# A change to a kernel

A Trainium2 kernel in raw Bass. Each change is traced through the code before it is run; then its result is given, and at the end why.

## The inputs

From the reference program:

~~~python
kernel_name = 'mk_decoder_postln_d2_seqx_r8_49f7e9'
~~~

The reference program's inputs, by name, type and shape:

~~~text
x: float32 [8, 56, 256]
ctx_2048: float32 [8, 1500, 256]
mask_BxS2_ik0: int32 [8, 1500]
L0_attn_Wq: float32 [256, 2048]
L0_attn_bq: float32 [2048]
L0_attn_Wk: float32 [256, 2048]
L0_attn_bk: float32 [2048]
L0_attn_Wv: float32 [256, 2048]
L0_attn_bv: float32 [2048]
L0_attn_Wo: float32 [2048, 256]
L0_attn_bo: float32 [256]
L0_xattn_Wq: float32 [256, 256]
L0_xattn_bq: float32 [256]
L0_xattn_Wkv: float32 [256, 512]
L0_xattn_bkv: float32 [512]
L0_xattn_Wp: float32 [256, 256]
L0_xattn_bp: float32 [256]
L0_ffn_w1: float32 [256, 256]
L0_ffn_w3: float32 [256, 256]
L0_ffn_w2: float32 [256, 256]
L0_ffn_wr: float32 [8, 256]
L1_attn_Wq: float32 [256, 256]
L1_attn_bq: float32 [256]
L1_attn_Wk: float32 [256, 256]
L1_attn_bk: float32 [256]
L1_attn_Wv: float32 [256, 256]
L1_attn_bv: float32 [256]
L1_attn_Wo: float32 [256, 256]
L1_attn_bo: float32 [256]
L1_xattn_Wq: float32 [256, 256]
L1_xattn_bq: float32 [256]
L1_xattn_Wk: float32 [256, 256]
L1_xattn_bk: float32 [256]
L1_xattn_Wv: float32 [256, 256]
L1_xattn_bv: float32 [256]
L1_xattn_Wo: float32 [256, 256]
L1_xattn_bo: float32 [256]
L1_xattn_ln_gamma: float32 [256]
L1_xattn_ln_beta: float32 [256]
L1_xattn_residual_scale: float32 []
L1_ffn_gate_weight: float32 [8, 256]
L1_ffn_gate_up_weights: float32 [8, 352, 256]
L1_ffn_down_weights: float32 [8, 256, 176]
L1_ffn_shared_gate_up: float32 [704, 256]
L1_ffn_shared_down: float32 [256, 352]
~~~

## The kernel

This version passes the check below. Parts that the changes do not touch are left out, as marked.

~~~python
from contextlib import ExitStack
import numpy as np
import concourse.bass as bass
from concourse import mybir
from concourse.alu_op_type import AluOpType as ALU
F32 = mybir.dt.float32
BF16 = mybir.dt.bfloat16
F16 = mybir.dt.float16
I16 = mybir.dt.int16
I32 = mybir.dt.int32
U32 = mybir.dt.uint32
ACT = mybir.ActivationFunctionType
AX = mybir.AxisListType
B, T, D, S = 8, 56, 256, 1500
TOKENS = B * T
TP = 2 * T
TT = TOKENS // TP
C2 = D // 128
# ... lines 19 to 46 left out
MAX_ROW = 32
# ... lines 48 to 65 left out
def linker(engine, sem, before=0):
    done = [before]
    def link(instruction):
        done[0] += 1
        instruction.then_inc(sem, 1)
        engine.wait_ge(sem, done[0])
    return link
# ... lines 73 to 97 stand in the diff
            last = nc.tensor.transpose(out[:, c, t * TP:(t + 1) * TP],
# ... lines 99 to 106 stand in the diff
    for g in range(GROUPS + 3):
        if g < GROUPS:
            p, heads = g // 4, range(4 * (g % 4), 4 * (g % 4) + 4)
            if g >= 2:
# ... lines 111 to 116 left out
        if 2 <= g <= GROUPS + 1:
# ... lines 118 to 121 left out
            for j in range(4):
                last = nc.tensor.transpose(pt[i % 2][0:TP, j * TP:(j + 1) * TP],
                                           k.prob[:, i % 2, j, :], k.ident[0:TP, 0:TP])
# ... lines 125 to 134 left out
def attention_vector(nc, dve, k, s, add_term, sc):
    n = [0]
    def link(ins):
        n[0] += 1
        ins.then_inc(s["t_link"], 1)
        dve.wait_ge(s["t_link"], n[0])
    for g in range(GROUPS + 1):
        if g < GROUPS:
# ... lines 143 to 148 left out
            nc.vector.tensor_reduce(k.row[:, g % 2, 0:4], k.shift[:, g % 2], AX.X, ALU.max, negate=True)\
                .then_inc(s["shifted"], 1)
        if g >= 1:
            i = g - 1
            dve.wait_ge(s["exp_done"], i + 1)
            link(nc.vector.reciprocal(k.row[:, i % 2, 8:12], k.row[:, i % 2, 4:8]))
            if i >= 2:
                dve.wait_ge(s["pT_ready"], i - 1)
            nc.vector.tensor_tensor(k.prob[:, i % 2], k.expo[:, i % 2],
                                    bcast(k.row[:, i % 2, 8:12].unsqueeze(2), [TP, 4, TP]),
                                    ALU.mult).then_inc(s["p_ready"], 1)
def attention_scalar(nc, act, k, s, pt, o, place_output):
    for g in range(GROUPS + 3):
        if g < GROUPS:
# ... lines 163 to 165 left out
            for j in range(4):
                last = nc.scalar.activation(k.expo[:, g % 2, j], k.shift[:, g % 2, j], ACT.Exp,
                                            bias=k.row[:, g % 2, j:j + 1],
                                            accum_out=k.row[:, g % 2, 4 + j:5 + j])
            last.then_inc(s["exp_done"], 1)
        if 2 <= g <= GROUPS + 1:
# ... lines 172 to 175 left out
            nc.scalar.activation(k.probT[:, i % 2], pt[i % 2][0:TP, 0:4 * TP].rearrange(
                "p (j t) -> p j t", j=4), ACT.Copy).then_inc(s["pT_sbuf"], 1)
# ... lines 178 to 181 left out
def attention_buffers(nc, ctx, k):
    buffer = lambda name: ctx.enter_context(nc.sbuf_tensor(f"{name}_{k.phase}", [TP, 2, 4, TP], F32))
    k.shift, k.expo, k.prob, k.probT = buffer("shift"), buffer("expo"), buffer("prob"), buffer("probT")
    k.row = ctx.enter_context(nc.sbuf_tensor(f"row_{k.phase}", [TP, 2, 12], F32))
def layer0_attention(nc, k, d):
    k.phase = "a0"
    with ExitStack() as ctx:
# ... lines 189 to 198 left out
        bo = sb("a0_bo", [TP, D])
# ... lines 200 to 204 left out
        s = k.sems("a0", "kv_w kv_bias kv_split kv_rows x wqk0 wqk1 wqk2 wqk3 wv wo bias qk_ready q_evac k_evac v_ready v_evac idm mask res y q_pair "
# ... lines 206 to 208 left out
        with nc.Block() as block:
            @block.sync
            def _(sp):
                sp.dma_start(k.x_T[:], d["x_T"].rearrange("(c p) n -> p c n", p=128)).then_inc(s["x"], 16)
                for i in range(4):
                    of = slice(i * 4 * DH0, (i + 1) * 4 * DH0)
                    for n, name in enumerate(("a0_Wq", "a0_Wk")):
                        sp.dma_start(w[:, n, :, of], d[name].rearrange("(c p) n -> p c n", p=128)[:, :, of])\
# ... lines 217 to 227 left out
            def _(pool):
                nc.gpsimd.memset(k.ident[:], 0.0).then_inc(s["idm"], 1)
                pool.wait_ge(s["idm"], 1)
                nc.gpsimd.affine_select(out=k.ident[:], in_=k.ident[:], compare_op=ALU.not_equal, fill=1.0,
                                        base=0, pattern=[[-1, 128]], channel_multiplier=1).then_inc(s["idm"], 1)
                pool.wait_ge(s["idm"], 2)
                nc.gpsimd.tensor_copy(k.ident_h[:], k.ident[:]).then_inc(s["idm"], 1)
# ... lines 235 to 245 left out
                for i in range(3):
                    split(nc.gpsimd.tensor_copy(bias_parts[:, i, :], kv_bias))
                    if i < 2:
                        split(nc.gpsimd.tensor_tensor(kv_bias, kv_bias, bias_parts[:, i, :], ALU.subtract))
# ... lines 250 to 259 left out
            def _(pe):
                pe.wait_ge(s["x"], 16)
                for h in range(H):
                    if h % 4 == 0:
                        pe.wait_ge(s[f"wqk{h // 4}"], 32)
                    for n in range(2):
                        if h >= 2:
                            pe.wait_ge(s["k_evac" if n else "q_evac"], h - 1)
                        for c in range(C2):
                            last = nc.tensor.matmul(ps[:, 2 * (h % 2) + n, 0:TOKENS],
                                                    w[:, n, c, h * DH0:(h + 1) * DH0], k.x_T[:, c, :],
# ... lines 271 to 273 left out
                for i in range(TT * 4):
# ... lines 275 to 277 left out
                    for c in range(C2):
                        last = nc.tensor.matmul(ps[0:TP, 4 + i % 2, :], k.x_T[:, c, t * TP:(t + 1) * TP],
# ... lines 280 to 294 left out
                attention_tensor(nc, pe, k, s, score_operands, value_product, sc, pt, o)
                pe.wait_ge(s["wo"], 16)
                pe.wait_ge(s["o_sbuf"], GROUPS)
                for t in range(TT):
# ... lines 299 to 305 stand in the diff
                act.dma_start(bqk[:], d["a0_bqk"]).then_inc(s["bias"], 16)
                act.dma_start(bv[:], d["a0_bv"].partition_broadcast(TP)).then_inc(s["bias"], 16)
                act.dma_start(bo[:], d["a0_bo"].partition_broadcast(TP)).then_inc(s["bias"], 16)
                act.dma_start(k.x_tok[:], d["x"].rearrange("(t p) n -> p t n", p=TP)).then_inc(s["bias"], 16)
                act.wait_ge(s["bias"], 64)
                for h in range(H):
                    act.wait_ge(s["qk_ready"], 2 * h + 1)
                    nc.scalar.activation(q_T[:, :, h], ps[:, 2 * (h % 2), 0:TOKENS], ACT.Identity,
                                         bias=bqk[:, 0, h:h + 1]).then_inc(s["q_evac"], 1)
                def place_output(g, bank):
                    h = 4 * (g % 4)
                    return nc.scalar.activation(
                        o_T[:, h:h + 4, (g // 4) * TP:(g // 4 + 1) * TP],
                        bank[:, 0:4 * TP].rearrange("p (j t) -> p j t", j=4), ACT.Copy)
# ... lines 320 to 322 left out
            def _(dve):
                link = linker(dve, s["res"])
                dve.wait_ge(s["bias"], 64)
                link(nc.vector.tensor_tensor(k.res[:], k.x_tok[:],
                                             bcast(bo[:].unsqueeze(1), [TP, TT, D]), ALU.add))
                for h in range(H):
                    dve.wait_ge(s["qk_ready"], 2 * h + 2)
                    nc.vector.tensor_scalar(k_T[:, h, :], ps[:, 2 * (h % 2) + 1, 0:TOKENS],
                                            bqk[:, 1, h:h + 1], None, ALU.add).then_inc(s["k_evac"], 1)
                for i in range(TT * 4):
                    t, n = i // 4, i % 4
                    dve.wait_ge(s["v_ready"], i + 1)
                    nc.vector.tensor_tensor(v[:, t, n * 512:(n + 1) * 512], ps[0:TP, 4 + i % 2, :],
                                            bv[:, n * 512:(n + 1) * 512], ALU.add).then_inc(s["v_evac"], 1)
                dve.wait_ge(s["mask"], 1)
                def add_term(g, out, scores):
                    return nc.vector.scalar_tensor_tensor(
# ... lines 340 to 347 stand in the diff
        h = 2 * pair + side
        for j, part in enumerate(K_PARTS):
            if part is not None:
                row = 64 * side + 16 * j
                sp.dma_start(k.kx[row:row + 16, pair % 2, at], k.k_parts[part, h * HD:(h + 1) * HD, at])\
# ... lines 353 to 370 left out
    pair, at = divmod(second(T) - BLOCKS - 2, BLOCKS)
    return pair if at == 0 and 0 <= pair < PAIRS - 1 else None
def steps(T):
# ... lines 374 to 383 left out
    if folded_pair(T) is not None:
        yield "fold", folded_pair(T)
def ring_places():
    at, n = {}, 0
# ... lines 388 to 397 left out
def layer0_cross_attention(nc, k, d):
    with ExitStack() as ctx:
# ... lines 400 to 421 left out
        v_max, v_unit = k.sum_all[0:KP, 0:D], k.sum_all[0:KP, D:2 * D]
        v_reduced, v_inv = k.sum_all[0:KP, 2 * D:3 * D], k.sum_all[0:KP, 3 * D:4 * D]
# ... lines 424 to 434 left out
        q_mixed = k.x_T[:].rearrange("p c n -> p (c n)")[:, 0:PAIRS * 64].bitcast(F16)\
# ... lines 436 to 438 left out
        row = sb("c0_row", [128, 3, 7])
# ... lines 440 to 448 left out
        scaled = late(TP, 10048, 1024).rearrange("p (g t a e) -> p g t a e", g=PAIRS, t=TT, a=2)
        inv = late(TP, 11072, PAIRS * TT * 2)
        ctx_rows = late(TP, 11136, 1024).rearrange("p (t n) -> p t n", t=TT)
# ... lines 452 to 459 stand in the diff
        side_k = k_back_all[:, 0:K_SLOTS * C2 * UNIT].rearrange("p (s c n) -> p s c n", s=K_SLOTS, c=C2)
        side_v = halves_all[0:KP, 0:V_SLOTS * 2 * H * (HD + 1)]\
            .rearrange("p (s t h e) -> p s t h e", s=V_SLOTS, t=2, e=HD + 1)
# ... lines 463 to 501 left out
        with nc.Block() as block:
            @block.sync
            def _(sp):
# ... lines 505 to 512 left out
                def max_rows_of_ones(slot):
                    for side in range(2):
                        row = 64 * side + MAX_ROW
                        sp.dma_start(kx[row:row + 16, slot, :].rearrange("p (b n) -> p b n", n=BLOCK),
# ... lines 517 to 538 left out
                def load_queries():
                    sp.wait_ge(cs["q_stored"], 16)
                    for side in range(2):
                        for j, part in enumerate(Q_PARTS):
                            if part is not None:
# ... lines 544 to 576 left out
                def load_projection():
                    sp.wait_ge(cs["v_times"], KT // V_STEP)
                    sp.dma_start(w, d["c0_Wp"].rearrange("(c p) n -> p c n", p=128)).then_inc(s["w"], 16)
                    sp.dma_start(bias, d["c0_bp"].partition_broadcast(TP)).then_inc(s["w"], 16)
# ... lines 581 to 611 left out
            def _(pool):
                nc.gpsimd.memset(ones_row[:], 1.0 / UNSCALE).then_inc(cs["ones_row"], 1)
                nc.gpsimd.memset(fold[:], 0.0).then_inc(s["const"], 1)
                def scale_back(r, u):
                    wait_unit(pool, cs["k_float"], r, u)
                    nc.gpsimd.tensor_tensor(
                        k_back[:, u % 3].rearrange("p j (h e) -> p j h e", e=HD),
                        k_back[:, u % 3].rearrange("p j (h e) -> p j h e", e=HD),
                        bcast(k_scale[:, u % 3, :].rearrange("p (j h) -> p j h", j=2).unsqueeze(3),
                              [KP, 2, H, HD]), ALU.mult).then_inc(cs["k_back"], 1)
                def low(r, u):
                    wait_unit(pool, cs["hi"], r, u)
                    nc.gpsimd.tensor_tensor(halves[:, u % 3, 1], k_back[:, u % 3], halves[:, u % 3, 0],
                                            ALU.subtract).then_inc(cs["lo"], 1)
# ... lines 626 to 632 left out
                for i in range(4):
                    pool.wait_ge(s["const"], i + 1)
                    of = slice((i % 2) * wide, (i % 2 + 1) * wide)
# ... lines 636 to 660 left out
                for n in range(PAIRS * KT):
                    pool.wait_ge(s["exp"], n + 1)
                    nc.gpsimd.tensor_scalar(probs[:, n % SLOTS], expo[:, n % SLOTS], ROUND_AT, 1.0,
                                            ALU.add, ALU.mult).then_inc(s["rounded"], 1)
            @block.tensor
            def _(pe):
                pe.wait_ge(cs["ones"], 1)
                def project(r, u):
# ... lines 669 to 671 left out
                    for kv in range(2):
                        of = slice(kv * D, (kv + 1) * D)
# ... lines 674 to 725 left out
                def first(T, t, a, n):
                    pair, at = divmod(T, BLOCKS)
                    of, q0 = slice(64 * a, 64 * a + 64), 64 * a + t * 128
# ... lines 729 to 787 left out
                def score(n):
# ... lines 789 to 793 left out
                    keys = slice(tile * KP, (tile + 1) * KP)
                    for a in range(2):
                        of = slice(64 * a, 64 * a + 64)
                        last = nc.tensor.matmul(ps[0:KP, 4 + 2 * (n % 2) + a, 0:TOKENS], kx[of, pair % 2, keys],
                                                qx[of, pair, :], start=True, stop=True)
# ... lines 799 to 871 left out
                transpose_rows(nc, k, ps[:, 0:2, 0:TOKENS], ctx_rows).then_inc(s["ctxT"], 1)
                pe.wait_ge(s["ctxT_sb"], 1)
                pe.wait_ge(s["w"], 32)
                for t in range(TT):
# ... lines 876 to 882 stand in the diff
                nc.vector.memset(ones[:], 0.0).then_inc(cs["vlink"], 1)
                dve.wait_ge(cs["vlink"], 1)
                nc.vector.memset(ones[0:3, :], 1.0).then_inc(cs["ones"], 1)
                nc.vector.memset(v_max[:], 0.0).then_inc(cs["vzero"], 1)
# ... lines 887 to 903 left out
                def quantise(r, u):
# ... lines 905 to 911 left out
                    nc.vector.tensor_scalar(k_scale[:, u % 3, :], k_max[:, u % 2, :], SPLIT_SCALE / 127.0,
                                            SPLIT_SCALE * 1e-8, ALU.mult, ALU.max).then_inc(cs["k_scale"], 1)
# ... lines 914 to 918 left out
                    nc.vector.scalar_tensor_tensor(
                        k_steps[:, u % 2].rearrange("p j (h e) -> p j h e", e=HD), heads, SPLIT_SCALE,
                        bcast(k_inv[:].rearrange("p (j h) -> p j h", j=2).unsqueeze(3), [KP, 2, H, HD]),
                        ALU.mult, ALU.mult).then_inc(cs["k_int"], 1)
                def query():
# ... lines 924 to 926 left out
                    link(nc.vector.tensor_tensor(q, q_ps, bcast(q_bias.unsqueeze(1), [TP, TT, D]), ALU.add))
                    link(nc.vector.tensor_reduce(q_max[:, 0, :], q_heads(q), AX.X, ALU.max,
                                                 apply_absolute_value=True))
                    link(nc.vector.tensor_scalar(q_max[:, 1, :], q_max[:, 0, :], 0.25 / 127.0, 1e-8,
                                                 ALU.mult, ALU.max))
                    link(nc.vector.reciprocal(q_max[:, 2, :], q_max[:, 1, :]))
                    link(nc.vector.tensor_scalar(q_max[:, 3, :], q_max[:, 2, :], 0.25, None, ALU.mult))
                    link(nc.vector.tensor_tensor(q_heads(q_steps), q_heads(q), each(3), ALU.mult))
                    link(nc.vector.scalar_tensor_tensor(q_heads(q_back), q_heads(q_steps), SPLIT_SCALE, each(1),
                                                        ALU.mult, ALU.mult))
                    for i in range(2):
                        nc.vector.tensor_copy(q_halves[:, i], (q_back, q)[i]).then_inc(cs["q_halves"], 1)
                        if i < 1:
                            dve.wait_ge(cs["q_halves"], i + 1)
                            link(nc.vector.tensor_tensor(q, q_back, q_halves[:, i], ALU.subtract))
# ... lines 942 to 958 left out
                def cut_maxima(pair, step):
                    if step > 0:
                        dve.wait_ge(s["link"], 6 * pair + step)
                    if step == 0:
                        last = nc.vector.tensor_reduce(row[:, 1, :], top[:, pair % 2], AX.X, ALU.max)
                    elif step == 1:
                        last = nc.vector.tensor_scalar(row[:, 0, :], row[:, 1, :], -UNSCALE, None, ALU.mult)
                    elif step % 2 == 0:
                        last = nc.vector.tensor_copy(row_parts[:, pair % 2, :, step // 2 - 1],
                                                     row[:, step // 2 - 1, :])
# ... lines 969 to 985 left out
                def value_scale():
                    dve.wait_ge(cs["v_reduced"], 1)
                    nc.vector.tensor_scalar(k.v_scale[0:KP, :], v_reduced, 1.0 / 127.0, 1e-8, ALU.mult, ALU.max)\
# ... lines 989 to 991 left out
                def take_side(part):
# ... lines 993 to 1004 left out
                    if kind == 0:
                        if m >= K_SLOTS and half == 0:
                            dve.wait_ge(k_stored[m % K_SLOTS], (m // K_SLOTS) * 16)
                        last = nc.vector.tensor_scalar(side_k[:, m % K_SLOTS, half, :], bank[:, 0:UNIT],
                                                       side_bk[:, half:half + 1], None, ALU.add)
                    else:
                        if m >= V_SLOTS and half == 0:
                            dve.wait_ge(v_stored[m % V_SLOTS], (m // V_SLOTS) * 16)
                        last = nc.vector.tensor_tensor(
                            side_v[:, m % V_SLOTS, half, :, 0:HD],
                            bank[0:KP, 0:D].rearrange("p (h e) -> p h e", e=HD),
                            side_bv[:].rearrange("p (h e) -> p h e", e=HD), ALU.add)
# ... lines 1017 to 1055 left out
                link(nc.vector.tensor_tensor(k.res[:], k.x_tok[:], bcast(bias.unsqueeze(1), [TP, TT, D]),
                                             ALU.add))
                flat = out.rearrange("p g t a e -> p (g t a) e")
                link(nc.vector.reciprocal(inv, flat[:, :, HD]))
                link(nc.vector.tensor_tensor(scaled.rearrange("p g t a e -> p (g t a) e"), flat[:, :, 0:HD],
                                             bcast(inv.unsqueeze(2), [TP, PAIRS * TT * 2, HD]), ALU.mult))
                nc.vector.tensor_tensor(
                    ctx_rows.rearrange("p t (g n) -> p g t n", g=PAIRS),
# ... lines 1064 to 1071 stand in the diff
                    wait_unit(act, cs["kv"], r, u)
                    nc.scalar.activation(v_rows[:, bass.ds(r * (2 * IN_LOOP) + 2 * u, 2), :],
                                         ps[0:KP, 2 * (u % 3) + 1, :].rearrange("p (j n) -> p j n", j=2),
                                         ACT.Copy).then_inc(cs["v_read"], 1)
                def to_float(r, u):
                    wait_unit(act, cs["k_int"], r, u)
                    wait_unit(act, cs["lo"], r, u, 3)
                    nc.scalar.activation(k_back[:, u % 3], k_steps[:, u % 2], ACT.Copy)\
                        .then_inc(cs["k_float"], 1)
                def high(r, u):
                    wait_unit(act, cs["k_back"], r, u)
                    wait_unit(act, cs["kT"], r, u, 3)
                    nc.scalar.activation(halves[:, u % 3, 0], k_back[:, u % 3], ACT.Copy).then_inc(cs["hi"], 1)
                def place_keys(r, u):
                    slot, at = (u // 2) % 3, slice((u % 2) * UNIT, (u % 2 + 1) * UNIT)
# ... lines 1087 to 1089 left out
                    nc.scalar.activation(
                        parts[:, slot, :, :, at].rearrange("p i c (j n) -> p (i c) j n", j=2),
                        turned[:, u % 2, :, :, :, 0:KP].rearrange("p i c j n -> p (i c) j n"),
                        ACT.Copy).then_inc(cs["placed"], 1)
# ... lines 1094 to 1107 left out
                def take_queries():
                    for i in range(2):
                        act.wait_ge(cs["q_turned"], i + 1)
                        nc.scalar.activation(q_halves_T[:, i], q_turned[:, i], ACT.Copy).then_inc(cs["q_out"], 1)
                rounds(act, step, flush)
                def value_steps(i):
# ... lines 1114 to 1116 left out
                    nc.scalar.activation(v_int[:, i % 2], v_rows[:, i * V_STEP:(i + 1) * V_STEP, :], ACT.Copy)\
                        .then_inc(cs["v_int"], 1)
                    act.wait_ge(cs["v_int"], i + 1)
                    nc.scalar.activation(v_steps[:, i * V_STEP:(i + 1) * V_STEP, :], v_int[:, i % 2], ACT.Copy)\
                        .then_inc(cs["v_steps"], 1)
                def take_side_keys(j):
# ... lines 1123 to 1126 left out
                    nc.scalar.activation(side_k[:, m % K_SLOTS, half, :], ps[:, 4 + half, 0:UNIT], ACT.Identity,
                                         bias=side_bk[:, half:half + 1]).then_inc(s["k_taken"], 1)
# ... lines 1129 to 1136 left out
                def take_groups(pair):
# ... lines 1138 to 1140 left out
                    nc.scalar.activation(groups_out[:, pair % 2, :], pv, ACT.Copy).then_inc(s["pv_sb"], 1)
                for n in range(PAIRS * KT):
# ... lines 1143 to 1145 left out
                    nc.scalar.activation(expo[:, n % SLOTS], ps[0:KP, 4 + 2 * (n % 2):6 + 2 * (n % 2), 0:TOKENS],
                                         ACT.Exp, scale=UNSCALE, bias=LN255).then_inc(s["exp"], 1)
# ... lines 1148 to 1151 left out
                nc.scalar.activation(ctx_T, ps[:, 0:2, 0:TOKENS], ACT.Copy).then_inc(s["ctxT_sb"], 1)
                norm_scalar(nc, act, k, s, ps[:, 4:6, 0:TOKENS])
def route_shift(nc, link, k, logits, shifted):
    r = k.route
    link(nc.vector.tensor_reduce(r[:, :, 24], logits, AX.X, ALU.max, negate=True))
    nc.vector.tensor_tensor(r[:, :, 0:8], logits, bcast(r[:, :, 24:25], [TP, TT, E]), ALU.add)\
        .then_inc(shifted, 1)
def route_choose(nc, link, k, gates, normalise, chosen):
# ... lines 1160 to 1164 left out
        last = nc.vector.max(r[:, t, 16:24], r[:, t, 0:8])
    link(last)
    for t in range(TT):
        last = nc.vector.max_index(k.route_at[:, t, :], r[:, t, 16:24], r[:, t, 0:8])
# ... lines 1169 to 1180 left out
    nc.vector.tensor_tensor(gates, gates, r[:, :, 8:16], ALU.add).then_inc(chosen, 1)
def layer0_mlp(nc, k, d):
    with ExitStack() as ctx:
# ... lines 1184 to 1195 left out
        with nc.Block() as block:
# ... lines 1197 to 1254 left out
            def _(dve):
# ... lines 1256 to 1268 left out
                norm_vector(nc, dve, link, k, s, y_sb[:])
def layer1_attention(nc, k, d):
    k.phase = "a1"
    with ExitStack() as ctx:
        sb = lambda n, sh, dt=F32: ctx.enter_context(nc.sbuf_tensor(n, sh, dt))
        w, wo, bqk, bv, bo = k.a1_weights
# ... lines 1275 to 1291 left out
        with nc.Block() as block:
# ... lines 1293 to 1297 left out
            def _(pool):
# ... lines 1299 to 1310 left out
                for h in range(H):
                    nc.gpsimd.tensor_scalar(term[:, h, :], place[:], float(-(T - 1)), float(np.float32(slopes[h])),
                                            ALU.add, ALU.mult).then_inc(s["const"], 1)
# ... lines 1314 to 1322 left out
            def _(pe):
                for n in range(2):
                    for o_ in range(C2):
                        for c in range(C2):
                            last = nc.tensor.matmul(ps[:, 2 * n + o_, 0:TOKENS],
                                                    w[:, n, c, o_ * 128:(o_ + 1) * 128], k.x_T[:, c, :],
                                                    start=(c == 0), stop=(c == C2 - 1))
                    last.then_inc(s["qk"], 1)
                for t in range(TT):
                    for c in range(C2):
                        last = nc.tensor.matmul(v_ps[:, t, :], k.x_T[:, c, t * TP:(t + 1) * TP], w[:, 2, c, :],
# ... lines 1334 to 1345 left out
                pe.wait_ge(s["o_sbuf"], GROUPS)
                transpose_rows(nc, k, ps[:, 0:2, 0:TOKENS], o_rows).then_inc(s["oT"], 1)
                pe.wait_ge(s["oT_sb"], 1)
                for t in range(TT):
# ... lines 1350 to 1356 stand in the diff
                act.wait_ge(s["qk"], 1)
                for c in range(C2):
                    nc.scalar.activation(q_T[:, c, :], ps[:, c, 0:TOKENS], ACT.Identity,
                                         bias=bqk[:, 0, c:c + 1]).then_inc(s["q_sb"], 1)
# ... lines 1361 to 1363 left out
                def place_output(g, bank):
                    h = 4 * (g % 4)
                    return nc.scalar.activation(o_rows[:, g // 4, h * HD:(h + 4) * HD], bank[0:TP, 0:4 * HD],
                                                ACT.Copy)
                attention_scalar(nc, act, k, s, pt, o, place_output)
                act.wait_ge(s["oT"], 1)
                nc.scalar.activation(o_T[:], ps[:, 0:2, 0:TOKENS], ACT.Copy).then_inc(s["oT_sb"], 1)
                norm_scalar(nc, act, k, s, ps[:, 2:4, 0:TOKENS])
            @block.vector
            def _(dve):
                link = linker(dve, s["link"])
                nc.vector.tensor_tensor(k.res[:], k.x_tok[:], bcast(bo[:].unsqueeze(1), [TP, TT, D]), ALU.add)
                dve.wait_ge(s["qk"], 2)
                for c in range(C2):
                    nc.vector.tensor_scalar(k_T[:, c, :], ps[:, 2 + c, 0:TOKENS], bqk[:, 1, c:c + 1], None,
                                            ALU.add).then_inc(s["k_sb"], 1)
                dve.wait_ge(s["v"], 1)
                nc.vector.tensor_tensor(v[:], v_ps, bcast(bv[:].unsqueeze(1), [TP, TT, D]), ALU.add)\
# ... lines 1382 to 1384 left out
                nc.vector.tensor_tensor(q_heads[:, 0], bcast(q_T[:, 0:1, :], [128, 8, TOKENS]),
                                        bcast(k.head_mask[:].unsqueeze(2), [128, 8, TOKENS]), ALU.mult)\
                    .then_inc(s["q_heads"], 1)
                dve.wait_ge(s["term"], 1)
                def add_term(g, out, scores):
                    h = 4 * (g % 4)
                    return nc.vector.scalar_tensor_tensor(
# ... lines 1392 to 1399 stand in the diff
    return last
def layer1_cross_attention(nc, k, d):
    with ExitStack() as ctx:
        sb = lambda n, sh, dt=F32: ctx.enter_context(nc.sbuf_tensor(n, sh, dt))
        TILES = S // KP
        w, bqk, rows_of, rs, mask_i = k.c1_weights
# ... lines 1406 to 1415 left out
        delta = sb("c1_delta", [TP, TT, D])
        ps = ctx.enter_context(nc.psum_tensor("c1_ps", [128, 8, 512], F32))
        s = k.sems("c1", "experts q q_sb q_heads zero attend scored "
                   "clip exp pv link acc_sb turned rows merged ctx_out y rs var2 std2 " + NORM_SEMS)
# ... lines 1420 to 1445 left out
        with nc.Block() as block:
# ... lines 1447 to 1457 left out
            def _(pe):
                for o in range(C2):
                    for c in range(C2):
                        last = nc.tensor.matmul(ps[:, 2 + o, 0:TOKENS], w[:, 0, c, o * 128:(o + 1) * 128],
                                                k.x_T[:, c, :], start=(c == 0), stop=(c == C2 - 1))
# ... lines 1463 to 1477 left out
                def tile(b, parity, i):
# ... lines 1479 to 1484 left out
                    for c in range(C2):
                        for a in range(2):
                            of, heads = slice(64 * a, 64 * a + 64), slice(4 * a, 4 * a + 4)
                            last = nc.tensor.matmul(
                                ps[0:KP, 2 + 2 * (i % 2) + a, c * 4 * T:(c + 1) * 4 * T].rearrange(
                                    "p (h t) -> p h t", h=4),
                                k_T[of, parity, c, i * KP:(i + 1) * KP], q_heads[of, c, heads, bass.ds(b * T, T)],
# ... lines 1492 to 1495 left out
                def turn(b, parity):
                    pe.wait_ge(s["acc_sb"], b + 1)
                    since(pe, s["ctx_out"], b, 2)
                    for n in range(4):
                        last = nc.tensor.matmul(ps[0:T, parity, n * 128:(n + 1) * 128],
                                                acc_sb[:, n * T:(n + 1) * T], k.ident[:], start=True, stop=True)
                    last.then_inc(s["turned"], 1)
                def merge(b, parity):
                    pe.wait_ge(s["rows"], b + 1)
                    for c in range(C2):
                        last = nc.tensor.matmul(ps[:, parity, c * T:(c + 1) * T],
                                                out[:, parity, c * 128:(c + 1) * 128], k.ident[0:T, 0:T],
# ... lines 1508 to 1510 left out
                                                              lambda: product(*before(KT - 1))))
                pe.wait_ge(s["ctx_out"], B)
                for t in range(TT):
# ... lines 1514 to 1520 stand in the diff
                act.wait_ge(s["q"], 1)
                act.wait_ge(s["rs"], 1)
                for c in range(C2):
                    nc.scalar.activation(q_T[:, c, :], ps[:, 2 + c, 0:TOKENS], ACT.Identity, scale=0.25,
                                         bias=bqk[:, 0, c:c + 1]).then_inc(s["q_sb"], 1)
# ... lines 1526 to 1528 left out
                def tile(b, parity, i):
# ... lines 1530 to 1533 left out
                    nc.scalar.activation(probs[:, i % 3], clipped[:, i % 2], ACT.Exp,
                                         scale=attend[:, 0, at], bias=attend[:, 1, at]).then_inc(s["exp"], 1)
                def merge(b, parity):
                    act.wait_ge(s["merged"], b + 1)
                    nc.scalar.activation(ctx_T[:, :, bass.ds(b * T, T)],
                                         ps[:, parity, 0:C2 * T].rearrange("p (c t) -> p c t", c=C2),
                                         ACT.Copy).then_inc(s["ctx_out"], 1)
                sequences(act, tile, ((8, merge),))
                act.wait_ge(s["var2"], 1)
                nc.scalar.activation(k.std[:], k.mv[:, :, 1], ACT.Sqrt, bias=EPS).then_inc(s["std2"], 1)
                norm_scalar(nc, act, k, s, ps[:, 2:4, 0:TOKENS])
            @block.vector
            def _(dve):
                nc.vector.memset(ps[:, 6:8, :], 0.0).then_inc(s["zero"], 1)
                nc.vector.tensor_scalar(bqk[:, 0, :], bqk[:, 0, :], 0.25, None, ALU.mult).then_inc(s["rs"], 1)
                nc.vector.tensor_scalar(rs[:], rs[:], 0.0, 0.3, ALU.max, ALU.min).then_inc(s["rs"], 1)
                nc.vector.tensor_scalar(attend[:, 0, :], mask_i[:], 0.5, None, ALU.is_gt).then_inc(s["attend"], 1)
                dve.wait_ge(s["attend"], 1)
                nc.vector.tensor_scalar(attend[:, 1, :], attend[:, 0, :], 50.0, -50.0, ALU.mult, ALU.add)\
                    .then_inc(s["attend"], 1)
                dve.wait_ge(s["q_sb"], C2)
                nc.vector.tensor_tensor(q_heads[:, 0], bcast(q_T[:, 0:1, :], [128, 8, TOKENS]),
                                        bcast(k.head_mask[:].unsqueeze(2), [128, 8, TOKENS]), ALU.mult)\
# ... lines 1557 to 1568 left out
                def normalise(b, parity):
                    dve.wait_ge(s["turned"], b + 1)
                    n = [0]
                    def link(ins):
                        n[0] += 1
                        ins.then_inc(s["link"], 1)
                        dve.wait_ge(s["link"], b * 5 + n[0])
                    total = turned(parity)[:, :, HD]
                    link(nc.vector.reciprocal(sums[:, 0, :], total))
                    link(nc.vector.tensor_tensor(sums[:, 1, :], sums[:, 0, :], total, ALU.mult))
                    link(nc.vector.tensor_scalar(sums[:, 2, :], sums[:, 1, :], 1e-8, None, ALU.add))
                    link(nc.vector.reciprocal(sums[:, 3, :], sums[:, 2, :]))
                    link(nc.vector.tensor_tensor(sums[:, 1, :], sums[:, 0, :], sums[:, 3, :], ALU.mult))
                    since(dve, s["merged"], b, 2)
                    nc.vector.tensor_tensor(
# ... lines 1584 to 1590 stand in the diff
                    n[0] += 1
# ... lines 1592 to 1604 stand in the diff
                for t in range(TT):
                    last = nc.vector.tensor_scalar(delta[:, t, :], delta[:, t, :], k.mv[:, t, 0:1],
                                                   k.rstd[:, t:t + 1], ALU.subtract, ALU.mult)
# ... lines 1608 to 1614 stand in the diff
def size(n):
    return min(128, FS - (n - EC) * 128) if n >= EC else 128
def attention_weights(nc, cross, own, k):
    sb = lambda ctx, n, sh, dt=F32: ctx.enter_context(nc.sbuf_tensor(n, sh, dt))
    k.c1_weights = (sb(cross, "c1_w", [128, 2, C2, D]), sb(cross, "c1_bqk", [128, 2, C2]),
                    {n: sb(cross, f"c1_{n}", [KP, D]) for n in ("bo", "gamma", "beta")},
# ... lines 1621 to 1624 left out
def load_attention(sp, k, d, loaded):
    w, wo, bqk, bv, bo = k.a1_weights
# ... lines 1627 to 1631 left out
    sp.dma_start(bo[:], d["a1_bo"].partition_broadcast(TP)).then_inc(loaded, 16)
    w, bqk, rows_of, rs, mask_i = k.c1_weights
# ... lines 1634 to 1638 left out
    sp.dma_start(rs[:], d["c1_scale"].partition_broadcast(TP)).then_inc(loaded, 16)
# ... lines 1640 to 1643 left out
def load_half(sp, k, n):
    k_T, v = k.c1_kv
    parity, half = n // 2 % 2, n % 2
    keys, tiles = slice(half * HALF, (half + 1) * HALF), slice(half * HALF_TILES, (half + 1) * HALF_TILES)
# ... lines 1648 to 1667 left out
        at = (n - EC) * 128
        sp.dma_start(wd[0:size(n), n, :], d["f1_Sd"][at:at + size(n), :]).then_inc(loaded, 16)
EXPERT_LOADS = 6 + SC
def layer1_experts(nc, k, d):
    with ExitStack() as ctx:
# ... lines 1673 to 1682 left out
                   "out " + NORM_SEMS)
        logits = ps[0:TP, 0, 0:TT * E].rearrange("p (t e) -> p t e", e=E)
        y = ps[0:TP, 6:8, :].rearrange("p b (t n) -> p (b t) n", n=D)
# ... lines 1686 to 1694 stand in the diff
                pool.wait_ge(s["sel"], 1)
                nc.gpsimd.affine_select(out=select[:], in_=select[:], compare_op=ALU.is_ge, fill=0.0, base=0,
                                        pattern=[[1, E * F]], channel_multiplier=-F).then_inc(s["sel"], 1)
# ... lines 1698 to 1701 left out
            def _(pe):
                for t in range(TT):
                    for c in range(C2):
                        last = nc.tensor.matmul(logits[:, t, :], k.x_T[:, c, t * TP:(t + 1) * TP], wr[:, c, :],
                                                start=(c == 0), stop=(c == C2 - 1))
                last.then_inc(s["logits"], 1)
                def up(n):
# ... lines 1709 to 1712 left out
                    of = sgu if n >= EC else wgu
                    at = (n - EC if n >= EC else n) * 128
                    for i in range(2):
                        for c in range(C2):
                            last = nc.tensor.matmul(ps[0:size(n), 2 * i + n % 2, 0:TOKENS],
                                                    of[:, i, c, at:at + size(n)], k.x_T[:, c, :],
                                                    start=(c == 0), stop=(c == C2 - 1))
                    if n < EC:
                        if n == 0:
                            pe.wait_ge(s["gates"], 1)
                            for t in range(TT):
                                tr = nc.tensor.transpose(ps[0:E, 5, t * TP:(t + 1) * TP], gates[:, t, :],
                                                         k.ident[0:TP, 0:TP])
# ... lines 1726 to 1744 left out
            def _(act):
# ... lines 1746 to 1748 left out
                nc.scalar.activation(gates_T[:], ps[0:E, 5, 0:TOKENS], ACT.Copy).then_inc(s["gT_sb"], 1)
# ... lines 1750 to 1756 left out
                nc.scalar.activation(k.std[:], k.mv[:, :, 1], ACT.Sqrt, bias=EPS).then_inc(s["std_ready"], 1)
            @block.vector
            def _(dve):
                link = linker(dve, s["link"])
                link(nc.vector.tensor_copy(k.res[:], k.x_tok[:]))
# ... lines 1762 to 1765 left out
                for n in range(EC + SC):
# ... lines 1767 to 1773 left out
                    nc.vector.tensor_tensor(to, silu[0:r, n % 2, :], ps[0:r, 2 + n % 2, 0:TOKENS], ALU.mult)\
                        .then_inc(s["mid"] if n < EC else s["inner"], 1)
                    if n < EC:
                        dve.wait_ge(s["mid"], n + 1)
                        nc.vector.tensor_tensor(inner[:, n % 2, :], mid[:], ps[:, 4 + n % 2, 0:TOKENS], ALU.mult)\
# ... lines 1779 to 1784 left out
    k.x_tok = sb("x_tok", [TP, TT, D])
    k.x_T = sb("x_T", [128, C2, TOKENS])
    k.res_all = sb("res", [128, TT * D])
    k.sum_all = sb("sum", [128, TT * D])
    k.res = k.res_all[0:TP, :].rearrange("p (t n) -> p t n", t=TT)
    k.sum = k.sum_all[0:TP, :].rearrange("p (t n) -> p t n", t=TT)
    k.stats = sb("stats", [TP, TT, 6])
    k.mv = sb("mv", [TP, TT, 2])
    k.std = sb("std", [TP, TT])
    k.rstd = sb("rstd", [TP, TT])
# ... lines 1795 to 1798 left out
    k.ident = sb("ident", [128, 128])
# ... lines 1800 to 1876 left out
~~~

## The check

Each version is built for the chip and then run in the instruction-level simulator with its race detector on. The run must end, and the outputs must be finite and agree with the reference within bounds. A version can fail by a data race, a semaphore race, a deadlock, NaN or inf, wrong values, a read of memory that it has not written, or a refusal by the build. The simulator fills memory that was never written with NaN and refuses most reads of bytes that still belong to an earlier tile. The race detector takes semaphore waits and drains, with what follows from them, as order. Queue order serves between TensorE's matmuls and transposes, except in the row-tile case below; on another engine it does not order a compute instruction's write after an earlier compute instruction's read, whatever the distance. It also counts as data races, when nothing orders them, two engines on one PSUM bank and 32-partition quadrant, reads included; two matmuls from different row tiles of one tiling mode into one bank and quadrant; and two Pool instructions in which different Q7 cores both read or both write the same 16 partitions, the cores being counted from each operand's start partition. A wait on an engine's compute instruction covers its earlier compute instructions. Most reads of SBUF or PSUM bytes last written under another tensor's name are refused, padding included.

## Change 1, to the kernel above

~~~diff
--- before.py
+++ after.py
@@ -73,25 +73,35 @@
 def bcast(ap, shape):
     return ap.broadcast_to(shape)
 NORM_SEMS = "var_ready std_ready x_ready xT_psum xT_ready"
-def norm_vector(nc, dve, link, k, s, y):
-    link(nc.vector.tensor_tensor(k.sum[:], y, k.res[:], ALU.add))
-    for t in range(TT):
-        last = nc.vector.bn_stats(k.stats[:, t, :], k.sum[:, t, :])
-    link(last)
-    for t in range(TT):
-        last = nc.vector.bn_aggr(k.mv[:, t, :], k.stats[:, t, :])
+def half_tiles(h):
+    return slice(h * TT // 2, (h + 1) * TT // 2)
+def norm_vector(nc, dve, link, k, s, y, ready=None):
+    for h in range(2):
+        of = half_tiles(h)
+        if ready is not None:
+            dve.wait_ge(ready, h + 1)
+        link(nc.vector.tensor_tensor(k.sum[:, of, :], y[:, of, :], k.res[:, of, :], ALU.add))
+        for t in range(TT)[of]:
+            last = nc.vector.bn_stats(k.stats[:, t, :], k.sum[:, t, :])
+        link(last)
+        for t in range(TT)[of]:
+            last = nc.vector.bn_aggr(k.mv[:, t, :], k.stats[:, t, :])
     last.then_inc(s["var_ready"], 1)
     dve.wait_ge(s["std_ready"], 1)
     link(nc.vector.reciprocal(k.rstd[:], k.std[:]))
-    for t in range(TT):
-        last = nc.vector.tensor_scalar(k.x_tok[:, t, :], k.sum[:, t, :], k.mv[:, t, 0:1],
-                                       k.rstd[:, t:t + 1], ALU.subtract, ALU.mult)
-    last.then_inc(s["x_ready"], 1)
+    for h in range(2):
+        for t in range(TT)[half_tiles(h)]:
+            last = nc.vector.tensor_scalar(k.x_tok[:, t, :], k.sum[:, t, :], k.mv[:, t, 0:1],
+                                           k.rstd[:, t:t + 1], ALU.subtract, ALU.mult)
+        last.then_inc(s["x_ready"], 1)
 def norm_scalar(nc, act, k, s, xT_psum):
     act.wait_ge(s["var_ready"], 1)
     nc.scalar.activation(k.std[:], k.mv[:, :, 1], ACT.Sqrt, bias=EPS).then_inc(s["std_ready"], 1)
-    act.wait_ge(s["xT_psum"], 1)
-    nc.scalar.activation(k.x_T[:], xT_psum, ACT.Copy).then_inc(s["xT_ready"], 1)
+    for h in range(2):
+        act.wait_ge(s["xT_psum"], h + 1)
+        nc.scalar.activation(k.x_T[:, :, h * 2 * TP:(h + 1) * 2 * TP],
+                             xT_psum[:, h, :].rearrange("p (c n) -> p c n", c=C2), ACT.Copy)\
+            .then_inc(s["xT_ready"], 1)
 def transpose_rows(nc, k, out, rows):
     for c in range(C2):
         for t in range(TT):
@@ -99,8 +109,14 @@
                                        rows[:, t, c * 128:(c + 1) * 128], k.ident[0:TP, 0:TP])
     return last
 def norm_tensor(nc, pe, k, s, xT_psum):
-    pe.wait_ge(s["x_ready"], 1)
-    transpose_rows(nc, k, xT_psum, k.x_tok).then_inc(s["xT_psum"], 1)
+    for h in range(2):
+        pe.wait_ge(s["x_ready"], h + 1)
+        for c in range(C2):
+            for t in range(TT)[half_tiles(h)]:
+                at = (c * 2 + t % 2) * TP
+                last = nc.tensor.transpose(xT_psum[:, h, at:at + TP], k.x_tok[:, t, c * 128:(c + 1) * 128],
+                                           k.ident[0:TP, 0:TP])
+        last.then_inc(s["xT_psum"], 1)
 ATT_SEMS = ("s_ready t_link shifted exp_done p_ready pT_ready pT_sbuf o_ready o_sbuf")
 GROUPS = TT * H // 4
 def attention_tensor(nc, pe, k, s, score_operands, value_product, sc, pt, o):
@@ -299,7 +315,8 @@
                     for h in range(H):
                         last = nc.tensor.matmul(y[:, t, :], o_T[:, h, t * TP:(t + 1) * TP], wo[:, h, :],
                                                 start=(h == 0), stop=(h == H - 1))
-                last.then_inc(s["y"], 1)
+                    if t % 2 == 1:
+                        last.then_inc(s["y"], 1)
                 norm_tensor(nc, pe, k, s, ps[:, 0:2, 0:TOKENS])
             @block.scalar
             def _(act):
@@ -340,8 +357,7 @@
                         out, scores[0:TP, 0:4 * TP].rearrange("p (j t) -> p j t", j=4), float(1.0 / np.sqrt(DH0)),
                         bcast(mask[:].unsqueeze(1), [TP, 4, TP]), ALU.mult, ALU.add)
                 attention_vector(nc, dve, k, s, add_term, sc)
-                dve.wait_ge(s["y"], 1)
-                norm_vector(nc, dve, link, k, s, y)
+                norm_vector(nc, dve, link, k, s, y, s["y"])
 def load_keys(sp, k, pair, chunk):
     at = slice(chunk * CHUNK, (chunk + 1) * CHUNK)
     for side in range(2):
@@ -452,8 +468,8 @@
         ctx_T = late(128, 0, 896).rearrange("p (c n) -> p c n", c=C2)
         v_sums = parts[0:KP].rearrange("p s i c n -> p (s i c n)")[:, 0:6 * 2 * D]\
             .rearrange("p (g a n) -> p g a n", g=6, a=2)
-        w = k.sum_all[:, 0:2 * D].rearrange("p (c n) -> p c n", c=C2)
-        bias = k.sum_all[0:TP, 2 * D:3 * D]
+        w = k.sum_all[:, 2 * D:4 * D].rearrange("p (c n) -> p c n", c=C2)
+        bias = k.sum_all[0:TP, 0:D]
         side_w = k.shared_w[:].rearrange("p (i c n) -> p i c n", i=2, c=C2)
         side_bk = sb("c0_sidebk", [128, C2])
         side_bv = k.shared_rows
@@ -876,7 +892,8 @@
                     for c in range(C2):
                         last = nc.tensor.matmul(y[:, t, :], ctx_T[:, c, t * TP:(t + 1) * TP], w[:, c, :],
                                                 start=(c == 0), stop=(c == C2 - 1))
-                last.then_inc(s["y"], 1)
+                    if t % 2 == 1:
+                        last.then_inc(s["y"], 1)
                 norm_tensor(nc, pe, k, s, ps[:, 4:6, 0:TOKENS])
             @block.vector
             def _(dve):
@@ -1064,8 +1081,7 @@
                     scaled.rearrange("p g t a e -> p g t (a e)"),
                     bcast(k.v_scale[0:TP, :].rearrange("p (g n) -> p g n", g=PAIRS).unsqueeze(2),
                           [TP, PAIRS, TT, 2 * HD]), ALU.mult).then_inc(s["ctx"], 1)
-                dve.wait_ge(s["y"], 1)
-                norm_vector(nc, dve, link, k, s, y)
+                norm_vector(nc, dve, link, k, s, y, s["y"])
             @block.scalar
             def _(act):
                 def keep_v(r, u):
@@ -1350,7 +1366,8 @@
                     for c in range(C2):
                         last = nc.tensor.matmul(y[:, t, :], o_T[:, c, t * TP:(t + 1) * TP], wo[:, c, :],
                                                 start=(c == 0), stop=(c == C2 - 1))
-                last.then_inc(s["y"], 1)
+                    if t % 2 == 1:
+                        last.then_inc(s["y"], 1)
                 norm_tensor(nc, pe, k, s, ps[:, 2:4, 0:TOKENS])
             @block.scalar
             def _(act):
@@ -1392,8 +1409,7 @@
                         out, scores[0:TP, 0:4 * TP].rearrange("p (j t) -> p j t", j=4), 1.0 / np.sqrt(HD),
                         term[:, h:h + 4, :], ALU.mult, ALU.add)
                 attention_vector(nc, dve, k, s, add_term, sc)
-                dve.wait_ge(s["y"], 1)
-                norm_vector(nc, dve, link, k, s, y)
+                norm_vector(nc, dve, link, k, s, y, s["y"])
 def mask_heads(nc, k, q_heads, q_T):
     for h in range(8):
         last = nc.scalar.activation(q_heads[:, 1, h, :], q_T[:, 1, :], ACT.Copy, scale=k.head_mask[:, h:h + 1])
@@ -1514,7 +1530,8 @@
                     for c in range(C2):
                         last = nc.tensor.matmul(y[:, t, :], ctx_T[:, c, t * TP:(t + 1) * TP], w[:, 1, c, :],
                                                 start=(c == 0), stop=(c == C2 - 1))
-                last.then_inc(s["y"], 1)
+                    if t % 2 == 1:
+                        last.then_inc(s["y"], 1)
                 norm_tensor(nc, pe, k, s, ps[:, 2:4, 0:TOKENS])
             @block.scalar
             def _(act):
@@ -1584,7 +1601,6 @@
                         out[:, parity].rearrange("p (h e) -> p h e", e=HD), turned(parity)[:, :, 0:HD],
                         bcast(sums[:, 1, :].unsqueeze(2), [T, H, HD]), ALU.mult).then_inc(s["rows"], 1)
                 sequences(dve, tile, ((2, keep), (5, normalise)))
-                dve.wait_ge(s["y"], 1)
                 n0 = B * 5
                 n = [n0]
                 def link(ins):
@@ -1592,13 +1608,17 @@
                     ins.then_inc(s["link"], 1)
                     dve.wait_ge(s["link"], n[0])
                 row = lambda name: bcast(rows_of[name][0:TP, :].unsqueeze(1), [TP, TT, D])
-                link(nc.vector.tensor_tensor(delta[:], y, row("bo"), ALU.add))
-                link(nc.vector.tensor_scalar(delta[:], delta[:], rs[:, 0:1], None, ALU.mult))
-                for t in range(TT):
-                    last = nc.vector.bn_stats(k.stats[:, t, :], delta[:, t, :])
-                link(last)
-                for t in range(TT):
-                    last = nc.vector.bn_aggr(k.mv[:, t, :], k.stats[:, t, :])
+                link(nc.vector.tensor_copy(k.res[:], k.x_tok[:]))
+                for h in range(2):
+                    of = half_tiles(h)
+                    dve.wait_ge(s["y"], h + 1)
+                    link(nc.vector.tensor_tensor(delta[:, of, :], y[:, of, :], row("bo")[:, of, :], ALU.add))
+                    link(nc.vector.tensor_scalar(delta[:, of, :], delta[:, of, :], rs[:, 0:1], None, ALU.mult))
+                    for t in range(TT)[of]:
+                        last = nc.vector.bn_stats(k.stats[:, t, :], delta[:, t, :])
+                    link(last)
+                    for t in range(TT)[of]:
+                        last = nc.vector.bn_aggr(k.mv[:, t, :], k.stats[:, t, :])
                 last.then_inc(s["var2"], 1)
                 dve.wait_ge(s["std2"], 1)
                 link(nc.vector.reciprocal(k.rstd[:], k.std[:]))
@@ -1608,7 +1628,6 @@
                 link(last)
                 link(nc.vector.tensor_tensor(delta[:], delta[:], row("gamma"), ALU.mult))
                 link(nc.vector.tensor_tensor(delta[:], delta[:], row("beta"), ALU.add))
-                link(nc.vector.tensor_copy(k.res[:], k.x_tok[:]))
                 norm_vector(nc, dve, link, k, s, delta[:])
 EC = E * F // 128
 SC = -(-FS // 128)
@@ -1686,9 +1705,11 @@
         with nc.Block() as block:
             @block.sync
             def _(sp):
-                sp.wait_ge(s["x_ready"], 1)
-                sp.dma_start(d["out"].rearrange("(t p) n -> p t n", p=TP), k.x_tok[:]).then_inc(s["out"], 16)
-                sp.wait_ge(s["out"], 16)
+                for h in range(2):
+                    sp.wait_ge(s["x_ready"], h + 1)
+                    sp.dma_start(d["out"].rearrange("(t p) n -> p t n", p=TP)[:, half_tiles(h), :],
+                                 k.x_tok[:, half_tiles(h), :]).then_inc(s["out"], 16)
+                sp.wait_ge(s["out"], 32)
             @block.gpsimd
             def _(pool):
                 nc.gpsimd.memset(select[:], 1.0).then_inc(s["sel"], 1)
~~~

### Trace

1. Hunks in order.
- `norm_vector`: two halves of TT = 448/112 = 4 tiles, optional waits on `ready`; `x_ready` rises twice.
- `norm_scalar`: two copies into `k.x_T`, `xT_ready` rises twice.
- `norm_tensor`: new column map in the two banks of `xT_psum`, `xT_psum` semaphore rises twice.
- a0, c0, a1, c1 TensorE: `y` increments at t = 1 and t = 3. Their DVE sides pass `s["y"]` or wait in a loop.
- c0: `w` moves to `sum_all` columns 512:1024, `bias` to 0:256.
- c1: the copy to `k.res` moves ahead of the `y` wait; the first delta work is halved.
- Experts: the store becomes two DMAs, final wait 32.

2. Index arithmetic. `slice(h * TT // 2, (h + 1) * TT // 2)` gives 0:2 for h = 0 and 2:4 for h = 1. `range(TT)[of]` yields 0,1 then 2,3. Every tile gets one `bn_stats` and one `bn_aggr`.

3. Transpose layout. `at = (c * 2 + t % 2) * TP`: c=0,t=0 gives 0; c=0,t=1 gives 112; c=1,t=0 gives 224; c=1,t=1 gives 336, ending at 448. For h = 1, t = 2,3 repeat those offsets in the second bank. ACT reads `xT_psum[:, h, :]` as (c n), n = 224, so c=1 starts at 224. It writes `k.x_T[:, c, h*224:(h+1)*224]`, which is columns t*112 for t = 2h, 2h+1. Both shapes are [128, 2, 224], and every byte of `x_T` is written.

4. Could ACT's read of half 0 meet TensorE's transposes of half 1 in one bank? Half 0 is in the first bank and half 1 in the second. The Trainium skill's PSUM page makes a collision a matter of the same bank and quadrant, so separate banks may overlap. The old layout put c on the bank axis and would have collided; the new index h removes that. The printed calls pass `ps[:, 0:2, 0:TOKENS]`, `4:6`, `2:4`, `2:4`. The layer0_mlp call is left out.

5. `x_T` write at `xT_psum` >= 1: TensorE may still transpose half 1, but that reads `x_tok` and `ident`. All projections from `x_T` precede the first transpose increment, and a wait on that covers them.

6. DVE against TensorE on `y`. TensorE increments after t=1, then writes t=2,3. DVE reads `y[:, 0:2, :]` after `ready` >= 1. Two tiles are 2*256*4 = 2048 bytes, exactly one bank when y is viewed as in experts, `"p b (t n) -> p (b t) n"`. The y definitions in a0, c0, a1 and c1 are left out; a matmul may not cross a bank, which agrees with two whole tiles per bank. DVE's second read follows `ready` >= 2, after TensorE's last y matmul. No printed line gives a shared bank.

7. `norm_vector` order on DVE. The sum add is linked before its `bn_stats`, and the last `bn_stats` of the half is linked before `bn_aggr`. Half 0's `bn_aggr` carries no increment, yet `var_ready` sits on half 1's later `bn_aggr` and covers it. ACT reads all of `k.mv` only after that. The reciprocal is linked before both loops of `tensor_scalar`. `xT_psum` half 0 is overwritten only after `x_ready` >= 1, which follows both y reads.

8. Link counts: `linker` adds one per call and waits for its own total, so two more links shift nothing. In c1 `n0 = B*5` = 40, normalise has waited up to 40, and the moved copy waits for 41.

9. c0 memory. With `w` still at 0:512, half 0's write of `k.sum[:, 0:2]` would hit weights that t = 2,3 still read. Now w is at 512:1024, touched by the half 1 add only after `y` >= 2. `bias` at 0:256 is read by the add into `k.res`, which is linked ahead of the norm. Both hazards close.

10. The new places cover other values: `v_reduced` at 512:768 and `v_inv` at 768:1024 now lie under w, `v_max` under bias. `load_projection` waits `cs["v_times"], KT // V_STEP`, all value multiplies. By the names, `v_inv` feeds those multiplies, and `value_scale` reads `v_reduced` to form `k.v_scale` before them. The instruction carrying `v_times` is left out, so this closes only as far as names and the full count go. `k.v_scale`, needed afterwards, is a separate name. The DMA writes all 128 partitions of w, under the same tensor `sum`, so no stale or unwritten read arises.

11. a0 and a1 now also write `k.sum[:, 0:2]` while y matmuls for t = 2,3 run. In a1 the stationary and moving inputs are `o_T` and `wo`, in a0 `o_T` and `wo`. Their definitions are left out in part; the printed lines give none inside `sum_all`. In c1 the norm adds start much later, after delta is finished.

12. c1's moved copy writes `k.res` while TensorE may read `ctx_T` and `w`. `w` is from `k.c1_weights`. Where `ctx_T` stands is left out, so an overlap with `res_all` cannot be shown. `k.x_tok` is stable until the norm, so the copied values are the same. Its link at 41 precedes the norm's read.

13. c1 delta halves: `row("bo")[:, of, :]` slices a stride-0 axis, giving [112,2,256]. The add and scaling are linked, then stats. `var2` on the last `bn_aggr` covers both halves. The norm rewrites `k.stats` and `k.mv` after linked readers.

14. Experts store. SP sends tiles 0:2 at `x_ready` >= 1 while DVE writes tiles 2:4, disjoint bytes. Two DMAs share `out`; the DMA page warns against partial counts on a shared semaphore, and here the sole wait is the full 32. Both `x_ready` increments come from DVE in order, so threshold 1 has one meaning.

15. Other waiters on `y`, `x_ready` or `xT_ready` at 1 may stand in omitted lines, such as a load over used weights; none is printed beyond those changed.

16. Weighing: no printed line yields a certain fault. The riskiest new access is the c0 `w` DMA onto `v_reduced` and `v_inv`, ordered by the `v_times` wait, with the early `k.sum` write closed by w's move to 512:1024. Remaining risk is a race through an unseen alias or waiter. The forecast is a pass.

Verdict before the run: it passes the check (chance of passing: 81 in 100).

### Result

The version passed the check.

## Why change 1 passed

A near version failed with a data race:

~~~text
RaceCondition: Single-core race (core 0)
WRITE(sum) without proper synchronization with prior op READ(sum) which is PE instruction #7887, but this WRITE is only synchronized with PE instructions through #7884.
Prior Instruction I-13250 :  PE Matmult out=[dt.float32@c0_ps_set+1792:[[4096, 112], [1, 256]]] in=[dt.float32@sum_set:[[1024, 128], [1, 256]], dt.float32@c0_values_set+12624:[[24576, 128], [1, 112]]] start_tensor_calc=True stop_tensor_calc=False tile_size=(128, 128) tile_position=(0, 0) 
[cut]
~~~

From that version to this one:

~~~diff
--- before.py
+++ after.py
@@ -469,6 +469,6 @@
         v_sums = parts[0:KP].rearrange("p s i c n -> p (s i c n)")[:, 0:6 * 2 * D]\
             .rearrange("p (g a n) -> p g a n", g=6, a=2)
-        w = k.sum_all[:, 0:2 * D].rearrange("p (c n) -> p c n", c=C2)
-        bias = k.sum_all[0:TP, 2 * D:3 * D]
+        w = k.sum_all[:, 2 * D:4 * D].rearrange("p (c n) -> p c n", c=C2)
+        bias = k.sum_all[0:TP, 0:D]
         side_w = k.shared_w[:].rearrange("p (i c n) -> p i c n", i=2, c=C2)
         side_bk = sb("c0_sidebk", [128, C2])
@@ -1706,7 +1706,9 @@
             @block.sync
             def _(sp):
-                sp.wait_ge(s["x_ready"], 1)
-                sp.dma_start(d["out"].rearrange("(t p) n -> p t n", p=TP), k.x_tok[:]).then_inc(s["out"], 16)
-                sp.wait_ge(s["out"], 16)
+                for h in range(2):
+                    sp.wait_ge(s["x_ready"], h + 1)
+                    sp.dma_start(d["out"].rearrange("(t p) n -> p t n", p=TP)[:, half_tiles(h), :],
+                                 k.x_tok[:, half_tiles(h), :]).then_inc(s["out"], 16)
+                sp.wait_ge(s["out"], 32)
             @block.gpsimd
             def _(pool):
~~~

The likeliest place to break was the c0 output projection. `norm_vector` now adds half 0 into `k.sum[:, 0:2, :]`, columns 0:512 of `sum`, after only `y` >= 1, while TensorE still runs the t = 2 and 3 matmuls. Those matmuls read `w`, which aliases `sum_all`. `w = k.sum_all[:, 2 * D:4 * D]` puts it at columns 512:1024, and only the half 1 add writes there, after `y` >= 2, that is after the last matmul.

The near version kept `w` at 0:512. Its message names a matmul reading `sum` from offset 0, 256 columns, starting a sum: the c = 0 weights. The output offset 1792 is 3*512+256, so t = 3 if y fills banks 2 and 3. With two matmuls per tile, #7887 at t = 3, c = 0 makes #7884 the t = 1, c = 1 matmul, where `y` first rises. The write was ordered only through that one.

`bias = k.sum_all[0:TP, 0:D]` is under the half 0 write, but its reader, the add into `k.res`, is linked earlier on the same engine.

The deciding rule is the stated check: waits, with what follows from them, give order across engines. The message applies it. In the kernel before the change, `y` rose once, after all the matmuls, and that protected `w` at 0:512.

On a chip. No chip run of this version is shown, and a pass in the simulator leaves that open.

The trace in hindsight. The forecast was right. Step 9 decided it: it names `w` at 0:512 as the hazard and the move to 512:1024 as the closure, which is what the near version's message shows. Steps 6, 10, 11, 12 and 15 rested partly on left-out lines: the y views, the carrier of `v_times`, the places of `o_T` and `ctx_T`, and unseen waiters. Step 10 also inferred the use of `v_inv` and `v_reduced` from names. The pass settles those doubts for the check. For c0, the message's offset 1792 fits step 6's one bank per half.

To carry over. When one completion signal is split into halves so that a consumer may write earlier, check which operands of the producer's remaining instructions alias the buffer that the consumer writes, and whether each alias lies only in the part written after the last signal.
